# A change to a kernel

A Trainium2 kernel in Tile for eight cores. Each change is traced through the code before it is run; then its result is given, and at the end why.

## The inputs

From the reference program:

~~~python
kernel_name = 'mk_xattn_ffn_d2_seqx_r8_6b52ad'
~~~

The reference program's inputs, by name, type and shape, before any split over the cores:

~~~text
x: bfloat16 [8, 128, 512]
ctx_4096: bfloat16 [8, 128, 512]
L0_xattn_Wt: bfloat16 [128, 128]
L0_xattn_Wp: bfloat16 [128, 128]
L0_xattn_Wg: bfloat16 [128, 128]
L0_xattn_Wz: bfloat16 [128, 16]
L0_xattn_gn_w: bfloat16 [128]
L0_xattn_gn_b: bfloat16 [128]
L0_ffn_weight_q: bfloat16 [512, 512]
L0_ffn_fp8_scales: bfloat16 [2048]
L0_ffn_bias: bfloat16 [512]
L1_xattn_Wq: bfloat16 [1536, 512]
L1_xattn_Wk: bfloat16 [384, 512]
L1_xattn_Wv: bfloat16 [384, 512]
L1_xattn_Wo: bfloat16 [512, 1536]
L1_ffn_kernel: bfloat16 [512, 512]
L1_ffn_bias: bfloat16 [512]
~~~

## The kernel

This version passes the check below.

~~~python
import math
from contextlib import ExitStack
import concourse.bass as bass
import concourse.tile as tile
from concourse import mybir
BF = mybir.dt.bfloat16
F16 = mybir.dt.float16
F32 = mybir.dt.float32
ALU = mybir.AluOpType
ACT = mybir.ActivationFunctionType
AX = mybir.AxisListType
ET = mybir.EngineType
MAGIC = 12582912.0
HB = 1536.0
def input_shard_spec():
    m = ("core_a", "core_b", "hbm")
    return {
        "x": (m, None, None),
        "ctx_4096": (m, None, None),
        "L1_xattn_Wq": (m, None),
        "L1_xattn_Wo": (m, None),
        "L1_ffn_kernel": (None, m),
    }
def kernel(tc, ins, outs):
    nc = tc.nc
    V, A, G, T, S = nc.vector, nc.scalar, nc.gpsimd, nc.tensor, nc.sync
    out = outs[0]
    es = ExitStack()
    with (
        tc.sbuf_pool(name="w", bufs=1) as wp,
        tc.sbuf_pool(name="wk", bufs=4) as sp,
        tc.psum_pool(name="pt", bufs=3) as ptp,
        tc.psum_pool(name="pm", bufs=2) as pmp,
        tc.psum_pool(name="pw", bufs=1) as pwp,
        tc.psum_pool(name="ps", bufs=2) as psp,
        tc.manual_schedule(engines={ET.PE, ET.DVE, ET.Activation, ET.Pool, ET.SP}),
    ):
        def sb(shape, dt, name):
            return wp.tile(shape, dt, name=name)
        def col(name, n=1):
            return wp.tile([128, n], F32, name=name)
        cs = sb([128, 512], BF, "cs")
        xs = sb([128, 512], BF, "xs")
        w0 = {n: sb([128, 128], BF, "n" + n) for n in ("Wp", "Wg", "Wt")}
        wz = sb([128, 16], BF, "wz")
        gnw = sb([128, 1], BF, "gnw")
        gnb = sb([128, 1], BF, "gnb")
        wqn = sb([128, 4, 512], BF, "wqn")
        fsc = sb([128, 4, 4], BF, "fsc")
        b0 = sb([128, 512], BF, "b0")
        b1 = sb([4, 512], BF, "b1")
        wkn = sb([128, 3, 512], BF, "wkn")
        wvn = sb([128, 3, 512], BF, "wvn")
        wqs = sb([96, 2, 512], BF, "wqs")
        wos = sb([128, 768], BF, "wos")
        kns = sb([128, 4, 64], BF, "kns")
        wqt = sb([128, 4, 2, 96], BF, "wqt")
        wot = sb([128, 12, 64], BF, "wot")
        wom = sb([128, 12], F32, "wom")
        womT = sb([128, 8, 12], F32, "womT")
        kdt = sb([128, 4, 64], BF, "kdt")
        wqT = sb([128, 8, 4 * 2 * 96], BF, "wqT")
        woT = sb([128, 8, 12 * 64], BF, "woT")
        kd = sb([128, 8, 4 * 64], BF, "kd")
        evs = [sb([128, 8, 256], BF, f"every{i}") for i in range(2)]
        cc = es.enter_context(tc.collective(replica_groups=[list(range(8))],
                                            shared_outs=[wqT[:], womT[:], woT[:], kd[:], evs[0][:], evs[1][:]], sems=6))
        S.dma_start(out=cs[:], in_=ins["ctx_4096"][0])
        A.dma_start(out=wz[:], in_=ins["L0_xattn_Wz"][:, :])
        A.dma_start(out=w0["Wg"][:], in_=ins["L0_xattn_Wg"][:, :])
        S.dma_start(out=xs[:], in_=ins["x"][0])
        S.dma_start(out=w0["Wp"][:], in_=ins["L0_xattn_Wp"][:, :])
        A.dma_start(out=w0["Wt"][:], in_=ins["L0_xattn_Wt"][:, :])
        nc.scalar.preload_act_table_set("natural_log_exp_and_others")
        S.dma_start(out=fsc[:], in_=ins["L0_ffn_fp8_scales"][:].rearrange("(b p k) -> p b k", p=128, k=4))
        S.dma_start(out=wqn[:], in_=ins["L0_ffn_weight_q"][:, :].rearrange("(b p) k -> p b k", p=128))
        S.dma_start(out=gnw[:], in_=ins["L0_xattn_gn_w"][:].rearrange("(p o) -> p o", o=1))
        S.dma_start(out=wqs[:], in_=ins["L1_xattn_Wq"][:, :].rearrange("(b p) k -> p b k", p=96))
        for h in range(2):
            S.dma_start(out=wos[64 * h:64 * h + 64, :], in_=ins["L1_xattn_Wo"][:, 768 * h:768 * h + 768])
        S.dma_start(out=b0[:], in_=ins["L0_ffn_bias"][:].rearrange("(o n) -> o n", o=1).to_broadcast([128, 512]))
        S.dma_start(out=wkn[:], in_=ins["L1_xattn_Wk"][:, :].rearrange("(b p) k -> p b k", p=128))
        S.dma_start(out=wvn[:], in_=ins["L1_xattn_Wv"][:, :].rearrange("(b p) k -> p b k", p=128))
        wzb = sb([128, 8, 16], BF, "wzb")
        idf = sb([128, 128], F32, "idf")
        gm = sb([128, 8, 16], F32, "gm")
        idb = sb([128, 128], BF, "idb")
        idh = sb([128, 128], F16, "idh")
        wrm = sb([128, 512], BF, "wrm")
        o512 = sb([128, 2], BF, "o512")
        eps = col("eps")
        hb16 = col("hb16")
        vv = sb([128, 2, 4, 97], BF, "vv")
        b4 = sb([128, 512], BF, "b4")
        q4 = sb([128, 128], BF, "q4")
        V.memset(wrm[:], 1.0)
        V.memset(eps[:], 1e-5)
        V.memset(o512[:], 0.0)
        V.memset(o512[0:64, 0:1], 1.0 / 512.0)
        V.memset(o512[64:128, 1:2], 1.0 / 512.0)
        V.memset(hb16[:], HB)
        V.memset(vv[:, :, :, 96:97], 1.0)
        V.memset(b4[:], 0.0)
        V.memset(q4[:], 0.0)
        G.memset(idf[:], 0.0)
        G.affine_select(out=idf[:], in_=idf[:], compare_op=ALU.not_equal, fill=1.0, base=0,
                        pattern=[[-1, 128]], channel_multiplier=1)
        G.memset(gm[:], 1.0 / 16.0)
        G.affine_select(out=gm[:], in_=gm[:], compare_op=ALU.is_ge, fill=0.0, base=0,
                        pattern=[[-16, 8], [0, 16]], channel_multiplier=1)
        G.affine_select(out=gm[:], in_=gm[:], compare_op=ALU.is_ge, fill=0.0, base=15,
                        pattern=[[16, 8], [0, 16]], channel_multiplier=-1)
        G.tensor_tensor(wzb[:], gm[:], wz[:].unsqueeze(1).to_broadcast([128, 8, 16]), ALU.mult)
        G.dma_start(out=gnb[:], in_=ins["L0_xattn_gn_b"][:].rearrange("(p o) -> p o", o=1))
        G.dma_start(out=kns[:], in_=ins["L1_ffn_kernel"][:, :].rearrange("(b p) f -> p b f", p=128))
        G.dma_start(out=b1[:], in_=ins["L1_ffn_bias"][:].rearrange("(o n) -> o n", o=1).to_broadcast([4, 512]))
        V.tensor_copy(idb[:], idf[:])
        V.tensor_copy(idh[:], idf[:])
        gmf = gm[:].rearrange("p a b -> p (a b)")
        def flat(t):
            return t[:].rearrange("p a b -> p (a b)")
        dm = pwp.tile([128, 512], F32, name="pw")
        def warm(n, t=None):
            for _ in range(n):
                T.matmul((t or dm)[:], lhsT=wrm[:, :128], rhs=wrm[:], start=True, stop=True)
        def warm_s(n):
            for _ in range(n):
                T.matmul(dm[:, :128], lhsT=wrm[:, :128], rhs=wrm[:, :128], start=True, stop=True)
        def tr(srcs, dt=BF):
            p = ptp.tile([128, 1024], dt, name="ptp")
            for i, s in enumerate(srcs):
                T.transpose(p[:, i * 128:(i + 1) * 128], s, (idb if dt is BF else idh)[:])
            return p
        nsc = -1.0 / math.sqrt(96.0)
        def bcast(dst, src, j):
            return cc.remote_dma_broadcast_einops(dst[:], src, remote_sem=cc.sems[j], repeat="R p f -> S p R f")
        junk = sb([128, 512], BF, "junk")
        sc_j = sb([128, 512], BF, "scj")
        warm(4)
        cst = col("cst", 6)
        cmv = col("cmv", 2)
        st = col("xst", 6)
        mv = col("xmv", 2)
        csc = sb([128, 512], BF, "csc")
        cmb = sb([128, 1], BF, "cmb")
        wgT = sb([128, 128], BF, "wgT")
        wzT = sb([128, 128], BF, "wzT")
        uT = sb([128, 128], BF, "uT")
        wpT = sb([128, 128], BF, "wpT")
        gsb = sb([128, 512], F32, "gsb")
        xh = sb([128, 512], BF, "xh")
        lx = col("lx")
        rx = col("rx")
        warm_s(5)
        V.bn_stats(cst[:], cs[:])
        V.bn_aggr(cmv[:], cst[:])
        V.bn_stats(st[:], xs[:])
        pz_ = tr([flat(wzb)])
        V.tensor_copy(wzT[:], pz_[:, :128])
        V.tensor_scalar(csc[:], cs[:], cmv[:, 0:1], None, ALU.subtract)
        V.bn_aggr(mv[:], st[:])
        p = tr([w0["Wg"][:]])
        A.copy(wgT[:], p[:, :128])
        V.tensor_copy(cmb[:], cmv[:, 0:1])
        A.activation(lx[:], mv[:, 1:2], ACT.Ln, bias=eps[:])
        p = tr([w0["Wp"][:]])
        warm_s(2)
        pz = psp.tile([128, 128], F32, name="ps")
        T.matmul(pz[:], lhsT=w0["Wt"][:], rhs=wzT[:], start=True, stop=True)
        V.tensor_copy(wpT[:], p[:, :128])
        A.copy(uT[:], pz[:])
        A.activation(rx[:], lx[:], ACT.Exp, scale=-0.5)
        pgg = pmp.tile([128, 512], F32, name="pm")
        T.matmul(pgg[:], lhsT=wgT[:], rhs=cs[:], start=True, stop=True)
        warm_s(1)
        fs32 = col("fs32", 4)
        V.tensor_copy(fs32[:], fsc[:, 2, :])
        V.tensor_scalar(xh[:], xs[:], mv[:, 0:1], rx[:], ALU.subtract, ALU.mult)
        A.copy(gsb[:], pgg[:])
        pwq = ptp.tile([128, 4, 2, 96], BF, name="ptp")
        def q_tr(d):
            for b in range(2):
                T.transpose(pwq[:, d, b, :], wqs[:, b, d * 128:(d + 1) * 128], idb[:96, :96])
        pu = psp.tile([128, 512], F32, name="ps")
        T.matmul(pu[:], lhsT=uT[:], rhs=csc[:], start=True, stop=True)
        pp = pmp.tile([128, 512], F32, name="pm")
        pub = pmp.tile([128, 1], F32, name="pm")
        T.matmul(pub[:], lhsT=uT[:], rhs=cmb[:], start=True, stop=True)
        T.matmul(pp[:], lhsT=wpT[:], rhs=xh[:], start=True, stop=True)
        wd = sb([128, 4, 4, 128], BF, "wd")
        def wd_block(b, eng, k0=0, k1=4):
            eng.tensor_tensor(wd[:, b, k0:k1], wqn[:, b, k0 * 128:k1 * 128].rearrange("p (k c) -> p k c", k=k1 - k0),
                              fsc[:, b, k0:k1].unsqueeze(2).to_broadcast([128, k1 - k0, 128]), ALU.mult)
        umv = col("umv", 4)
        V.memset(umv[:, 1:2], 0.0)
        xsc = sb([128, 512], F32, "xsc")
        G.tensor_tensor(xsc[:], xs[:], csc[:], ALU.add)
        A.activation(sc_j[:], pu[:], ACT.Square, scale=1.0 / math.sqrt(512.0), accum_out=umv[:, 2:3])
        arow = col("arow")
        V.tensor_copy(umv[:, 0:1], pub[:])
        V.tensor_scalar(umv[:, 3:4], umv[:, 0:1], umv[:, 0:1], None, ALU.mult)
        gnw32 = col("gnw32")
        V.scalar_tensor_tensor(junk[:], pp[:], 1.0, gsb[:], ALU.mult, ALU.mult, accum_out=arow[:])
        wd_block(0, G)
        wd_block(1, G)
        def wd2(k):
            A.activation(wd[:, 2, k, :], wqn[:, 2, k * 128:(k + 1) * 128], ACT.Copy, scale=fs32[:, k:k + 1])
        wd2(0)
        warm(2)
        cT = sb([128, 4, 128], BF, "cT")
        pa_ = pmp.tile([128, 1], F32, name="pm")
        pg = psp.tile([128, 2], F32, name="ps")
        T.matmul(pg[:], lhsT=gmf, rhs=umv[:, 0:4:3], start=True, stop=False)
        T.matmul(pg[:], lhsT=gmf, rhs=umv[:, 1:3], start=False, stop=True)
        T.matmul(pa_[:], lhsT=gmf, rhs=arow[:], start=True, stop=True)
        pc = pwp.tile([128, 1024], BF, name="pw")
        for i in range(4):
            T.transpose(pc[:, i * 128:(i + 1) * 128], cs[:, i * 128:(i + 1) * 128], idb[:])
        for d in range(4):
            q_tr(d)
        pom = pmp.tile([128, 12], F32, name="pm")
        for i in range(6):
            T.matmul(pom[:].rearrange("p (h i) -> p i h", h=2)[:, i, :], lhsT=wos[:, i * 128:(i + 1) * 128],
                     rhs=o512[:], start=True, stop=True)
        gs = col("gs", 4)
        at = col("at", 6)
        A.activation(gs[:, 2:3], pg[:, 0:1], ACT.Square)
        wd2(1)
        A.activation(at[:, 0:1], pa_[:], ACT.Square, scale=256.0)
        wd_block(3, V, 0, 2)
        V.tensor_scalar(gs[:, 3:4], pg[:, 1:2], gs[:, 2:3], 0.0, ALU.subtract, ALU.max)
        base = sb([128, 512], F32, "base")
        V.tensor_scalar(base[:], xsc[:], mv[:, 0:1], None, ALU.subtract)
        wd_block(3, V, 2, 4)
        V.tensor_scalar(gnw32[:], gnw[:], 256.0, None, ALU.mult)
        A.activation(at[:, 1:2], at[:, 0:1], ACT.Ln, scale=gs[:, 3:4], bias=eps[:])
        A.activation(at[:, 2:3], at[:, 1:2], ACT.Exp, scale=-0.5)
        al = col("al")
        V.scalar_tensor_tensor(al[:], pa_[:], at[:, 2:3], gnw32[:], ALU.mult, ALU.mult)
        x1b = sb([128, 512], BF, "x1b")
        V.scalar_tensor_tensor(x1b[:], pu[:], al[:], base[:], ALU.mult, ALU.add)
        base2 = sb([128, 512], F32, "base2")
        G.tensor_tensor(base2[:], base[:], b0[:], ALU.add)
        wd2(2)
        wd2(3)
        A.copy(wom[:], pom[:])
        inc_m = bcast(womT, wom[:], 5)
        A.activation(wqt[:].rearrange("p a b c -> p (a b c)"), pwq[:].rearrange("p a b c -> p (a b c)"), ACT.Copy, scale=nsc)
        inc_q = bcast(wqT, wqt[:].rearrange("p a b c -> p (a b c)"), 0)
        wkT = sb([128, 4, 384], BF, "wkT")
        wvT = sb([128, 4, 384], BF, "wvT")
        kT = sb([96, 4, 256], BF, "kT")
        kvs = [(dst, src[:, b, d * 128:(d + 1) * 128]) for dst, src in ((wkT, wkn), (wvT, wvn))
               for d in range(4) for b in range(3)]
        def kv_tr(j):
            return tr([s for _, s in kvs[j * 8:j * 8 + 8]])
        def kv_ev(j, p):
            if j == 0:
                A.copy(flat(wkT)[:, 0:1024], p[:])
            elif j == 1:
                V.tensor_copy(flat(wkT)[:, 1024:1536], p[:, :512])
                A.copy(flat(wvT)[:, 0:512], p[:, 512:])
            else:
                A.copy(flat(wvT)[:, 512:1536], p[:])
        def k_mm(xT, j, hs, eng=None, hold=False):
            pk = pmp.tile([96, 4, 128], F32, name="pm") if j else psp.tile([96, 4, 128], F32, name="ps")
            for i, h in enumerate(hs):
                for d in range(4):
                    T.matmul(pk[:, i, :], lhsT=wkT[:, d, h * 96:(h + 1) * 96], rhs=xT[:, d, :],
                             start=d == 0, stop=d == 3)
            def ev():
                (V.tensor_copy if eng is V else A.copy)(kT[:, hs[0]:hs[-1] + 1, j * 128:(j + 1) * 128], pk[:, :len(hs), :])
            if hold:
                return ev
            ev()
        pvs = []
        def vv_ev(eng=V):
            pv, j = pvs.pop()
            (A.copy if eng is A else V.tensor_copy)(vv[:, j, :, 0:96], pv[:])
        def vv_mm(xT, j, eng, ev=True):
            pv = pmp.tile([128, 4, 96], F32, name="pm") if j else psp.tile([128, 4, 96], F32, name="ps")
            for d in range(4):
                T.matmul(pv[:].rearrange("p a b -> p (a b)"), lhsT=xT[:, d, :], rhs=wvT[:, d, :], start=d == 0, stop=d == 3)
            pvs.append((pv, j))
            if ev:
                vv_ev(eng)
        wdT = sb([128, 4, 512], BF, "wdT")
        pwd = [ptp.tile([128, 2, 4, 128], BF, name="ptp") for _ in range(2)]
        for bs_ in ((0, 2, 3), (1,)):
            for k2 in range(2):
                for b in bs_:
                    for k in range(2):
                        T.transpose(pwd[k2][:, k, b, :], wd[:, b, k2 * 2 + k, :], idb[:])
        A.copy(wdT[:, 0:2, :].rearrange("p a b -> p (a b)"), pwd[0][:].rearrange("p a b c -> p (a b c)"))
        V.tensor_copy(wdT[:, 2:4, :].rearrange("p a b -> p (a b)"), pwd[1][:].rearrange("p a b c -> p (a b c)"))
        p0 = pmp.tile([128, 1024], BF, name="pm")
        po_ = pmp.tile([128, 12, 64], BF, name="pm")
        def wo_tr(a, b):
            for i in range(a, b):
                T.transpose(po_[:].rearrange("p (h i) r -> p i h r", h=2)[:, i], wos[:, i * 128:(i + 1) * 128], idb[:])
        pass
        p = tr([x1b[:, i * 128:(i + 1) * 128] for i in range(4)])
        x1T = sb([128, 4, 128], BF, "x1T")
        V.tensor_copy(flat(x1T), p[:, :512])
        V.tensor_copy(gs[:, 0:1], pg[:, 0:1])
        for i in range(8):
            T.transpose(p0[:, i * 128:(i + 1) * 128], kvs[i][1], idb[:])
        wo_tr(0, 1)
        py = psp.tile([128, 512], F32, name="ps")
        for k in range(4):
            T.matmul(py[:], lhsT=x1T[:, k, :], rhs=wdT[:, k, :], start=k == 0, stop=k == 3)
        ssq = col("ssq", 3)
        A.activation(sc_j[:], x1b[:], ACT.Square, accum_out=ssq[:, 0:1])
        A.activation(ssq[:, 1:2], ssq[:, 0:1], ACT.Ln, scale=1.0 / 512, bias=eps[:])
        r1 = col("r1")
        A.activation(r1[:], ssq[:, 1:2], ACT.Exp, scale=-0.5)
        A.copy(flat(cT), pc[:, :512])
        U16 = mybir.dt.uint16
        kab = sb([128, 4, 64], BF, "kab")
        km = sb([128, 3, 64], BF, "km")
        am = wp.tile([64, 3], F32, name="am")
        kt = sb([128, 4, 64], F32, "kt")
        dg = wp.tile([128, 128], F32, name="dg")
        onf = wp.tile([128, 128], F32, name="onf")
        G.memset(onf[:], 1.0)
        G.memset(dg[:], 0.0)
        kR = sb([128, 2, 64], F32, "kR")
        def kq_a0():
            V.tensor_scalar(kab[:].bitcast(U16), kns[:].bitcast(U16), 0x7FFF, None, ALU.bitwise_and)
            V.tensor_tensor(km[:, 1:3, :], kab[:, 0:2, :], kab[:, 2:4, :], ALU.max)
            V.tensor_tensor(km[:, 0, :], km[:, 1, :], km[:, 2, :], ALU.max)
        def kq_a1():
            pk_ = ptp.tile([128, 128], BF, name="ptp")
            T.transpose(pk_[:], km[:, 0:2, :].rearrange("p a b -> p (a b)"), idb[:])
            V.tensor_reduce(am[:, 0:1], pk_[:64], axis=AX.X, op=ALU.max)
            V.tensor_scalar(am[:, 1:2], am[:, 0:1], 1e-30, 1.0 / 127.0, ALU.max, ALU.mult)
        def kq_a2():
            V.reciprocal(am[:, 2:3], am[:, 1:2])
            for j in range(2):
                G.tensor_scalar(dg[:64, j * 64:j * 64 + 64], idf[:64, :64], am[:, 1 + j:2 + j], 0.0, ALU.mult, ALU.add)
        def kq_b():
            pR = ptp.tile([128, 128], F32, name="ptp")
            T.matmul(pR[:], lhsT=onf[:], rhs=dg[:], start=True, stop=True)
            A.copy(kR[:].rearrange("p a b -> p (a b)"), pR[:])
            G.tensor_tensor(kt[:], kns[:], kR[:, 1, :].unsqueeze(1).to_broadcast([128, 4, 64]), ALU.mult)
            G.tensor_scalar(kt[:], kt[:], 1.0, MAGIC, ALU.mult, ALU.add)
            G.tensor_scalar(kt[:], kt[:], -MAGIC, 1.0, ALU.add, ALU.mult)
            G.tensor_tensor(kdt[:], kt[:], kR[:, 0, :].unsqueeze(1).to_broadcast([128, 4, 64]), ALU.mult)
        x1p = sb([128, 512], F32, "x1p")
        V.scalar_tensor_tensor(x1p[:], pu[:], al[:], base2[:], ALU.mult, ALU.add)
        kq_a0()
        kv_ev(0, p0)
        p1 = kv_tr(1)
        p2 = kv_tr(2)
        wo_tr(1, 6)
        x2 = sb([128, 512], F32, "x2")
        bmv = col("bmv", 6)
        V.scalar_tensor_tensor(x2[:], py[:], r1[:], x1p[:], ALU.mult, ALU.add, accum_out=bmv[:, 2:3])
        V.tensor_copy(flat(wkT)[:, 1024:1536], p1[:, :512])
        V.tensor_scalar(bmv[:, 3:4], bmv[:, 2:3], bmv[:, 2:3], -1.0 / (512.0 * 512.0), ALU.mult, ALU.mult)
        V.tensor_scalar(bmv[:, 0:1], bmv[:, 2:3], 1.0 / 512, None, ALU.mult)
        V.tensor_scalar(bmv[:, 4:5], bmv[:, 3:4], eps[:], None, ALU.add)
        A.activation(sc_j[:], x2[:], ACT.Square, accum_out=bmv[:, 5:6])
        l2 = col("l2")
        r2 = col("r2")
        A.activation(l2[:], bmv[:, 5:6], ACT.Ln, scale=1.0 / 512, bias=bmv[:, 4:5])
        A.activation(r2[:], l2[:], ACT.Exp, scale=-0.5)
        V.tensor_copy(flat(wvT)[:, 0:512], p1[:, 512:])
        kq_a1()
        kc_ev = k_mm(cT, 0, [0, 1, 2, 3], None, True)
        A.copy(flat(wvT)[:, 512:1536], p2[:])
        bq = sb([4, 512], F32, "bq")
        bh = sb([4, 512], BF, "bh")
        bl = sb([4, 512], BF, "bl")
        bs = sb([4, 3], F32, "bs")
        def kw_bias(i):
            if i == 0:
                V.tensor_reduce(bs[:, 2:3], b1[:], axis=AX.X, op=ALU.max, apply_absolute_value=True)
                return
            V.tensor_scalar(bs[:, 0:1], bs[:, 2:3], 1e-30, 1.0 / 32767.0, ALU.max, ALU.mult)
            V.reciprocal(bs[:, 1:2], bs[:, 0:1])
            G.tensor_scalar(bq[:], b1[:], bs[:, 1:2], MAGIC, ALU.mult, ALU.add)
            G.tensor_scalar(bq[:], bq[:], -MAGIC, bs[:, 0:1], ALU.add, ALU.mult)
            G.tensor_copy(bh[:], bq[:])
            G.tensor_scalar(bl[:], bh[:], idf[:4, 1:2], 0.0, ALU.mult, ALU.add)
            G.tensor_tensor(b4[:4], bq[:], bl[:], ALU.subtract)
        x2h = sb([128, 512], BF, "x2h")
        x2l = sb([128, 512], BF, "x2l")
        x2d = sb([128, 512], F32, "x2d")
        nm2 = col("nm2")
        V.tensor_scalar(nm2[:], bmv[:, 2:3], -1.0 / 512, None, ALU.mult)
        G.tensor_scalar(x2h[:], x2[:], 1.0, nm2[:], ALU.mult, ALU.add)
        G.tensor_tensor(x2d[:], x2[:], x2h[:], ALU.subtract)
        G.tensor_scalar(x2l[:], x2d[:], 1.0, nm2[:], ALU.mult, ALU.add)
        x2n = sb([128, 512], BF, "x2n")
        xT2 = sb([128, 4, 128], BF, "xT2")
        pxs = []
        pv0 = psp.tile([128, 4, 96], F32, name="ps")
        def pv_mm(d):
            T.matmul(pv0[:].rearrange("p a b -> p (a b)"), lhsT=cT[:, d, :], rhs=wvT[:, d, :], start=d == 0, stop=d == 3)
        for j in range(2):
            h = slice(256 * j, 256 * j + 256)
            V.tensor_scalar(x2n[:, h], x2[:, h], bmv[:, 0:1], r2[:], ALU.subtract, ALU.mult)
            pxs.append(tr([x2n[:, i * 128:(i + 1) * 128] for i in range(2 * j, 2 * j + 2)]))
            if j == 0:
                pv_mm(0)
        kq_a2()
        V.tensor_copy(flat(xT2)[:, 0:256], pxs[0][:, :256])
        A.copy(flat(xT2)[:, 256:512], pxs[1][:, :256])
        pv_mm(1)
        pv_mm(2)
        kc_ev()
        pvs.append((pv0, 0))
        cc.wait_inc(cc.sems[5], inc_m, acquire=[womT[:]])
        wobm = col("wobm", 12)
        V.tensor_reduce(wobm[:], womT[:].rearrange("p r k -> p k r"), axis=AX.X, op=ALU.add)
        cc.wait_inc(cc.sems[0], inc_q, acquire=[wqT[:]])
        R = col("R", 4)
        G.tensor_tensor(R[:, 0:1], umv[:, 0:1], gs[:, 0:1], ALU.subtract)
        G.tensor_tensor(R[:, 0:1], R[:, 0:1], al[:], ALU.mult)
        G.tensor_tensor(R[:, 1:2], mv[:, 0:1], gnb[:], ALU.add)
        G.tensor_tensor(R[:, 1:2], R[:, 1:2], cmv[:, 0:1], ALU.add)
        G.tensor_tensor(R[:, 2:3], R[:, 1:2], R[:, 0:1], ALU.add)
        qT = sb([96, 16, 128], BF, "qT")
        osb = sb([128, 16, 96], BF, "osb")
        of = flat(osb)
        oT = sb([128, 12, 128], BF, "oT")
        mn = col("mn", 16)
        rs = col("rs", 16)
        def q_half(g, u, eng):
            pq = ptp.tile([96, 2, 128], F32, name="ptp")
            for i in range(2):
                h = g * 4 + u * 2 + i
                for d in range(4):
                    o = (d * 2 + h % 2) * 96
                    T.matmul(pq[:, i, :], lhsT=wqT[:, h // 2, o:o + 96], rhs=xT2[:, d, :], start=d == 0, stop=d == 3)
            (V.tensor_copy if eng is V else A.copy)(qT[:, g * 4 + u * 2:g * 4 + u * 2 + 2, :], pq[:])
        def q_mm(g, eng=None):
            pq = pmp.tile([96, 4, 128], F32, name="pm")
            for i in range(4):
                h = g * 4 + i
                for d in range(4):
                    o = (d * 2 + h % 2) * 96
                    T.matmul(pq[:, i, :], lhsT=wqT[:, h // 2, o:o + 96], rhs=xT2[:, d, :], start=d == 0, stop=d == 3)
            (V.tensor_copy if eng is V else A.copy)(qT[:, g * 4:g * 4 + 4, :], pq[:])
        Ps, PTs = {}, {}
        def s_half(g, u, mid=None):
            if u == 0:
                Ps[g] = sp.tile([128, 4, 256], BF, name="P")
            ps = psp.tile([128, 2, 256], F32, name="ps")
            for i in range(2):
                T.matmul(ps[:, i, :], lhsT=qT[:, g * 4 + u * 2 + i, :], rhs=kT[:, g, :], start=True, stop=True)
            h0 = g * 4 + u * 2
            V.tensor_reduce(mn[:, h0:h0 + 2], ps[:], axis=AX.X, op=ALU.min)
            if mid:
                mid()
            for i in range(2):
                A.activation(Ps[g][:, u * 2 + i, :], ps[:, i, :], ACT.Exp, bias=mn[:, h0 + i:h0 + i + 1], scale=-1.0)
        def s_mm(g):
            s_half(g, 0)
            s_half(g, 1)
        def p_tr(g, both=False):
            P = Ps[g]
            PT = sp.tile([128, 8, 128], BF, name="PT")
            hv = [(i, s) for i in range(4) for s in range(2)]
            if both:
                for e, h in ((V.tensor_copy, 0), (A.copy, 4)):
                    p = tr([P[:, i, s * 128:(s + 1) * 128] for i, s in hv[h:h + 4]])
                    e(flat(PT)[:, h * 128:h * 128 + 512], p[:, :512])
            else:
                p = tr([P[:, i, s * 128:(s + 1) * 128] for i, s in hv])
                V.tensor_copy(flat(PT), p[:])
            PTs[g] = PT
        def v_mm(g, mid=None):
            PT = PTs[g]
            po = pmp.tile([128, 4, 97], F32, name="pm")
            for i in range(4):
                for s in range(2):
                    T.matmul(po[:, i, :], lhsT=PT[:, i * 2 + s, :], rhs=vv[:, s, g, :], start=s == 0, stop=s == 1)
            V.reciprocal(rs[:, g * 4:g * 4 + 4], po[:, :, 96])
            if mid:
                mid()
            V.tensor_tensor(osb[:, g * 4:g * 4 + 4, :], po[:, :, 0:96],
                            rs[:, g * 4:g * 4 + 4].unsqueeze(2).to_broadcast([128, 4, 96]), ALU.mult)
        def o_tr(g):
            p = tr([of[:, i * 128:(i + 1) * 128] for i in range(3 * g, 3 * g + 3)])
            A.copy(oT[:, 3 * g:3 * g + 3, :].rearrange("p a b -> p (a b)"), p[:, :384])
        def w_mm(g):
            for j in range(2):
                for k in range(3 * g, 3 * g + 3):
                    T.matmul(pw[j][:, :256].rearrange("p (r n) -> p r n", r=4), lhsT=oT[:, k, :],
                             rhs=woT[:, 4 * j:4 * j + 4, k * 64:(k + 1) * 64], start=False, stop=k == 11)
        pk0 = pmp.tile([96, 128], F32, name="pm")
        for d in range(4):
            if d == 2:
                pv_mm(3)
            T.matmul(pk0[:], lhsT=wkT[:, d, 0:96], rhs=xT2[:, d, :], start=d == 0, stop=d == 3)
        V.tensor_copy(kT[:, 0, 128:256], pk0[:])
        vv_ev(A)
        V.tensor_tensor(wot[:], po_[:], wobm[:].unsqueeze(2).to_broadcast([128, 12, 64]), ALU.subtract)
        inc_o = bcast(woT, flat(wot), 1)
        q_half(0, 0, A)
        q_half(0, 1, V)
        HV = (slice(0, 256), slice(256, 512))
        pw = [pwp.tile([128, 257], F32, name="pw")]
        V.memset(pw[0][:, 256:257], 127e-30)
        def res_mm(j, lo):
            T.matmul(pw[j][:, :256], lhsT=idb[:], rhs=(x2l if lo else x2h)[:, HV[j]], start=not lo, stop=False)
        s_half(0, 0)
        k_mm(xT2, 1, [1], A)
        s_half(0, 1)
        q_half(1, 0, V)
        q_half(1, 1, V)
        k_mm(xT2, 1, [2, 3], V)
        s_half(1, 0, kq_b)
        inc_k = bcast(kd, flat(kdt), 2)
        s_half(1, 1)
        p_tr(0)
        q_half(2, 0, V)
        q_half(2, 1, V)
        kw_bias(0)
        q_half(3, 0, A)
        s_half(2, 0, lambda: q_half(3, 1, A))
        s_half(2, 1)
        kw_bias(1)
        p_tr(1)
        vv_mm(xT2, 1, A)
        s_half(3, 0)
        res_mm(0, 0)
        res_mm(0, 1)
        s_half(3, 1)
        v_mm(0)
        pw.append(psp.tile([128, 256], F32, name="ps"))
        p_tr(2, True)
        v_mm(1)
        res_mm(1, 0)
        res_mm(1, 1)
        o_tr(0)
        p_tr(3, True)
        v_mm(2)
        cc.wait_inc(cc.sems[1], inc_o, acquire=[woT[:]])
        cc.wait_inc(cc.sems[2], inc_k, acquire=[kd[:]])
        w_mm(0)
        o_tr(1)
        v_mm(3)
        wob = sb([128, 12], BF, "wob")
        V.tensor_copy(wob[:], wobm[:])
        o_tr(2)
        w_mm(1)
        o_tr(3)
        w_mm(2)
        w_mm(3)
        pm3 = pmp.tile([128, 1], F32, name="pm")
        for k in range(12):
            T.matmul(pm3[:], lhsT=oT[:, k, :], rhs=wob[:, k:k + 1], start=k == 0, stop=k == 11)
        c = col("c", 16)
        ca = col("ca", 5)
        cb = col("cb")
        cb2 = col("cb2")
        dm2 = psp.tile([128, 512], F32, name="ps")
        warm(5, dm2)
        pf = [pmp.tile([128, 257], F32, name="pm")]
        V.memset(pf[0][:, 256:257], 127e-30)
        V.tensor_reduce(c[:, 4:5], pw[0][:], axis=AX.X, op=ALU.max, apply_absolute_value=True)
        A.activation(sc_j[:, :256], pw[0][:, :256], ACT.Square, accum_out=ca[:, 0:1])
        A.activation(cb2[:], ca[:, 0:1], ACT.Identity, scale=1.0 / 512, bias=eps[:])
        V.tensor_reduce(c[:, 5:6], pw[1][:], axis=AX.X, op=ALU.max, apply_absolute_value=True)
        A.activation(sc_j[:, 256:], pw[1][:, :256], ACT.Square, accum_out=cb[:])
        V.tensor_scalar(c[:, 6:7], c[:, 4:5], c[:, 5:6], 1.0 / 127.0, ALU.max, ALU.mult)
        V.reciprocal(c[:, 7:8], c[:, 6:7])
        xr = sb([128, 512], F16, "xr")
        V.tensor_scalar(xr[:, HV[0]], pw[0][:, :256], c[:, 7:8], HB, ALU.mult, ALU.add)
        A.activation(xr[:, HV[1]], pw[1][:, :256], ACT.Identity, scale=c[:, 7:8], bias=hb16[:])
        A.activation(ca[:, 1:2], cb[:], ACT.Ln, scale=1.0 / 512, bias=cb2[:])
        A.activation(ca[:, 2:3], ca[:, 1:2], ACT.Exp, scale=0.5)
        A.activation(q4[:, 0:2], ca[:, 2:3].to_broadcast([128, 2]), ACT.Copy, scale=c[:, 7:8])
        xT3 = sb([128, 4, 128], BF, "xT3")
        for j in range(2):
            p = tr([xr[:, i * 128:(i + 1) * 128] for i in range(2 * j, 2 * j + 2)], F16)
            V.tensor_scalar(flat(xT3)[:, HV[j]], p[:, :256], HB, None, ALU.subtract)
        pf.append(pmp.tile([128, 256], F32, name="pm"))
        def f_mm(j, ks):
            for k in ks:
                T.matmul(pf[j][:, :256].rearrange("p (r n) -> p r n", r=4), lhsT=xT3[:, k, :],
                         rhs=kd[:, 4 * j:4 * j + 4, k * 64:(k + 1) * 64], start=k == 0, stop=False)
        def f_bias(j):
            T.matmul(pf[j][:, :256], lhsT=qr[:], rhs=b4[:, HV[j]], start=False, stop=True)
        f_mm(0, (0, 1))
        pq4 = ptp.tile([128, 128], BF, name="ptp")
        T.transpose(pq4[:], q4[:], idb[:])
        qr = sb([128, 128], BF, "qr")
        A.copy(qr[:], pq4[:])
        A.activation(ca[:, 4:5], ca[:, 1:2], ACT.Exp, scale=-0.5)
        A.activation(ca[:, 3:4], ca[:, 4:5], ACT.Copy, scale=c[:, 6:7])
        f_mm(0, (2, 3))
        f_mm(1, (0, 1))
        f_bias(0)
        f_mm(1, (2, 3))
        f_bias(1)
        V.tensor_scalar(R[:, 3:4], pm3[:], bmv[:, 0:1], R[:, 2:3], ALU.add, ALU.add)
        x3p = sb([128, 512], F32, "x3p")
        for j in range(2):
            A.activation(x3p[:, HV[j]], pw[j][:, :256], ACT.Identity, bias=R[:, 3:4])
        ym = col("ym", 6)
        for j in range(2):
            V.tensor_reduce(ym[:, j:j + 1], pf[j][:], axis=AX.X, op=ALU.max, apply_absolute_value=True)
        V.tensor_scalar(ym[:, 3:4], ym[:, 0:1], ym[:, 1:2], 1.0 / 127.0, ALU.max, ALU.mult)
        V.reciprocal(ym[:, 2:3], ym[:, 3:4])
        V.tensor_scalar(ym[:, 4:5], ym[:, 3:4], ca[:, 3:4], None, ALU.mult)
        yr = sb([128, 512], mybir.dt.int8, "yr")
        V.tensor_scalar(yr[:, HV[0]], pf[0][:, :256], ym[:, 2:3], None, ALU.mult)
        A.activation(yr[:, HV[1]], pf[1][:, :256], ACT.Copy, scale=ym[:, 2:3])
        incs = []
        for j in range(2):
            mine = sb([128, 256], BF, f"mine{j}")
            V.scalar_tensor_tensor(mine[:], yr[:, HV[j]], ym[:, 4:5], x3p[:, HV[j]], ALU.mult, ALU.add)
            incs.append(bcast(evs[j], mine[:], 3 + j))
        def store(j):
            for r in range(2):
                (S if r else A).dma_start(out=out[4 * r:4 * r + 4, :, HV[j]].rearrange("r p f -> p r f"),
                                          in_=evs[j][:, 4 * r:4 * r + 4, :])
        for j in range(2):
            cc.wait_inc(cc.sems[3 + j], incs[j], acquire=[evs[j][:]])
            if j == 1:
                es.close()
            store(j)
~~~

## The check

Each version is built for the chip and then run in the instruction-level simulator with its race detector on. The run must end, and the outputs must be finite and agree with the reference within bounds. A version can fail by a data race, a semaphore race, a deadlock, NaN or inf, wrong values, a read of memory that it has not written, or a refusal by the build. The simulator fills memory that was never written with NaN and refuses most reads of bytes that still belong to an earlier tile. Tile gives a tile its slot at its first write; tiles of one tag take their slots in the order in which the code first writes them, while other ready work may be reordered; a deadlock over slots is found when the kernel is built.

## Change 1, to the kernel above

~~~diff
--- before.py
+++ after.py
@@ -206,6 +206,7 @@
         def wd2(k):
             A.activation(wd[:, 2, k, :], wqn[:, 2, k * 128:(k + 1) * 128], ACT.Copy, scale=fs32[:, k:k + 1])
         wd2(0)
+        wd2(1)
         warm(2)
         cT = sb([128, 4, 128], BF, "cT")
         pa_ = pmp.tile([128, 1], F32, name="pm")
@@ -218,14 +219,10 @@
             T.transpose(pc[:, i * 128:(i + 1) * 128], cs[:, i * 128:(i + 1) * 128], idb[:])
         for d in range(4):
             q_tr(d)
-        pom = pmp.tile([128, 12], F32, name="pm")
-        for i in range(6):
-            T.matmul(pom[:].rearrange("p (h i) -> p i h", h=2)[:, i, :], lhsT=wos[:, i * 128:(i + 1) * 128],
-                     rhs=o512[:], start=True, stop=True)
         gs = col("gs", 4)
         at = col("at", 6)
         A.activation(gs[:, 2:3], pg[:, 0:1], ACT.Square)
-        wd2(1)
+        wd2(2)
         A.activation(at[:, 0:1], pa_[:], ACT.Square, scale=256.0)
         wd_block(3, V, 0, 2)
         V.tensor_scalar(gs[:, 3:4], pg[:, 1:2], gs[:, 2:3], 0.0, ALU.subtract, ALU.max)
@@ -241,8 +238,22 @@
         V.scalar_tensor_tensor(x1b[:], pu[:], al[:], base[:], ALU.mult, ALU.add)
         base2 = sb([128, 512], F32, "base2")
         G.tensor_tensor(base2[:], base[:], b0[:], ALU.add)
-        wd2(2)
         wd2(3)
+        wdT = sb([128, 4, 512], BF, "wdT")
+        pwd = [ptp.tile([128, 2, 4, 128], BF, name="ptp") for _ in range(2)]
+        def wd_tr(b, k2):
+            for k in range(2):
+                T.transpose(pwd[k2][:, k, b, :], wd[:, b, k2 * 2 + k, :], idb[:])
+        for b in (0, 2, 3):
+            wd_tr(b, 0)
+        pom = pmp.tile([128, 12], F32, name="pm")
+        for i in range(6):
+            T.matmul(pom[:].rearrange("p (h i) -> p i h", h=2)[:, i, :], lhsT=wos[:, i * 128:(i + 1) * 128],
+                     rhs=o512[:], start=True, stop=True)
+        for b in (0, 3, 2):
+            wd_tr(b, 1)
+        wd_tr(1, 0)
+        wd_tr(1, 1)
         A.copy(wom[:], pom[:])
         inc_m = bcast(womT, wom[:], 5)
         A.activation(wqt[:].rearrange("p a b c -> p (a b c)"), pwq[:].rearrange("p a b c -> p (a b c)"), ACT.Copy, scale=nsc)
@@ -284,13 +295,6 @@
             pvs.append((pv, j))
             if ev:
                 vv_ev(eng)
-        wdT = sb([128, 4, 512], BF, "wdT")
-        pwd = [ptp.tile([128, 2, 4, 128], BF, name="ptp") for _ in range(2)]
-        for bs_ in ((0, 2, 3), (1,)):
-            for k2 in range(2):
-                for b in bs_:
-                    for k in range(2):
-                        T.transpose(pwd[k2][:, k, b, :], wd[:, b, k2 * 2 + k, :], idb[:])
         A.copy(wdT[:, 0:2, :].rearrange("p a b -> p (a b)"), pwd[0][:].rearrange("p a b c -> p (a b c)"))
         V.tensor_copy(wdT[:, 2:4, :].rearrange("p a b -> p (a b)"), pwd[1][:].rearrange("p a b c -> p (a b c)"))
         p0 = pmp.tile([128, 1024], BF, name="pm")
~~~

### Trace

1. Hunks, in order.
 - Hunk 1 adds `wd2(1)` after `wd2(0)`: ScalarE writes `wd[:, 2, 1, :]` with scale `fs32[:, 1:2]`.
 - Hunk 2 removes the `pom` tile and its six matmuls (tag "pm") from after `q_tr`, and turns the old `wd2(1)` into `wd2(2)`.
 - Hunk 3 drops the later `wd2(2)`, keeps `wd2(3)`, moves up `wdT` and the two `pwd` tiles (tag "ptp"), defines `wd_tr`, and issues the transposes with `pom` between them.
 - Hunk 4 removes the old `wdT`, `pwd` and transpose loop. The two evacuations into `wdT` stay.

2. Coverage of `wd2`. Calls are now 0, 1 (before `warm(2)`), 2 (after the Square into `gs[:, 2:3]`) and 3 (after `base2`). Each k in 0..3 occurs once, so all four blocks of `wd[:, 2]` are written. The scale comes from `V.tensor_copy(fs32[:], fsc[:, 2, :])`, which stands well above. `wqn` is loaded by a DMA at the top. The call has the same form as before, with an SBUF input, a `[128, 1]` F32 scale and a BF output in SBUF, all legal for ScalarE.

3. Coverage of the transposes. The old loop made b in {0,2,3} for k2 = 0 and 1, then b = 1 for k2 = 0 and 1, with k in 0..1: 4 * 2 * 2 = 16. The new order is (0,0), (2,0), (3,0); `pom`; (0,1), (3,1), (2,1); (1,0), (1,1). That is 8 calls of 2, again 16. First trip: `wd_tr(0, 0)` writes `pwd[0][:, 0, 0, :]` and `pwd[0][:, 1, 0, :]` from `wd[:, 0, 0]` and `wd[:, 0, 1]`. Middle trip: `wd_tr(3, 1)` writes `pwd[1][:, 0..1, 3]` from `wd[:, 3, 2..3]`. Last: `wd_tr(1, 1)` writes `pwd[1][:, 0..1, 1]` from `wd[:, 1, 2..3]`. Every (k, b) cell of both tiles is filled before `A.copy(wdT[:, 0:2, :]...)` and its V twin, so no unwritten PSUM is evacuated.

4. Are all `wd` sources written earlier in the code than their first read? `wd_block(0, G)` and `wd_block(1, G)` stand before `wd2(0)`. `wd_block(3, V, 0, 2)` and `(3, V, 2, 4)` stand before `al`. `wd2(3)` stands directly above `wdT`. All precede the first `wd_tr`, so each read has a recorded writer, and the dependency tracking generates the cross-engine waits. The moved names also resolve: `idb` and `wd` exist, and `pwd` is bound before `wd_tr` is called.

5. Slots of "ptp", three buffers. First writes run wzb transpose, Wg, Wp, `pwq`, `pwd[0]`, `pwd[1]`, x1b transpose, the same sequence as before the change. `pwq` takes the slot freed by `V.tensor_copy(wzT...)`. `pwd[0]` and `pwd[1]` need the ones freed by `A.copy(wgT...)` and `V.tensor_copy(wpT...)`, both far above. The x1b transpose then needs one of `pwq`, `pwd[0]`, `pwd[1]` freed; `pwq` is freed by the `wqt` activation. On ScalarE that sits behind `wd2(3)` and `A.copy(wom[:], pom[:])`. What these need is examined next.

6. Could `A.copy(wom[:], pom[:])` and TensorE wait on each other? TensorE reaches `pom` after `wd_tr(0,0)`, `wd_tr(2,0)`, `wd_tr(3,0)`. Those need `wd_block(0, G)`, `wd2(0)`, `wd2(1)` and `wd_block(3, V, 0, 2)`. Both ScalarE calls precede the wom copy on its queue, and the V block waits for nothing derived from `pom`. After `pom`, `wd_tr(2, 1)` needs `wd2(2)` and `wd2(3)`, also ahead of the wom copy. Thus ScalarE needs only a TensorE instruction whose inputs are all DMA loads or earlier ScalarE, VectorE or GpSimd work. The circle does not form.

7. The chain behind `wd2(3)`: the Ln into `at[:, 1:2]` needs `gs[:, 3:4]` from V, which needs `gs[:, 2:3]` from ScalarE and `pg` from TensorE. `pg` is issued before the transposes. `wd2(2)` now sits between the two Squares and needs nothing but `fs32` and `wqn`. V's `wd_block(3, ...)` has no `pom` input either. This chain drains without the moved instructions.

8. Slots of "pm", two buffers. First writes: `pgg`, `pub`, `pp`, `pa_`, `pom`, `p0`, `po_`; `pom` still follows `pa_` and precedes `p0`. When `pom` is first written, `pub` was freed by the copy into `umv[:, 0:1]`, and `pp` is freed by the `arow` instruction, which is above `wd_block(0, G)`. Then `p0` needs `pa_`, last read by the `al` instruction on V, and `po_` needs `pom`, read by the wom copy. Neither reader depends on `p0` or `po_`. Order and releases hold.

9. PSUM bits and banks. Each `pom` matmul is `start=True, stop=True`; a later start clears bits, not data, as the Trainium skill states under PSUM, and no column is accumulated afterwards. `pom` lies in its own "pm" bank between transposes that write "ptp" banks. A `pwd` tile is 2 * 4 * 128 bf16 = 2048 B, one bank. The transposes write full 128-column unit-step runs, so each pair is an aligned word; interleaving with `pom` changes no bank's content. No group is open in those banks.

10. Engine overlap on a bank: `pwd` is read only after both `wd_tr(1, ...)`, by separate engines on separate tiles. `pg` and `pa_` readers are unchanged, and `pc` stays in "pw" until the `cT` copy.

11. Collectives. `inc_m = bcast(womT, wom[:], 5)` and `inc_q` keep their code order and their sources' writers. The removed blocks held no explicit waits. The engine behind the broadcast is not printed; if it is GpSimd, `wd_block(0, G)` and `wd_block(1, G)` are still ahead of it, so TensorE's inputs do not queue behind the broadcast.

12. Space: `wdT` is moved, not added, and no new tile exists, so SBUF and the eight PSUM banks are unchanged.

13. Weighing: no fault was found. The riskiest new access is the `pom` matmul set placed behind the `wd` transposes while ScalarE waits on it in order; it is closed by `wd2(3)` standing before `A.copy(wom[:], pom[:])`. The arithmetic is identical, only its order differs. The forecast is a pass.

Verdict before the run: it passes the check (chance of passing: 93 in 100).

### Result

The version passed the check.

## Why change 1 passed

A near version produced NaN or inf:

~~~text
concourse.bass_interp.WorkerFailure: Worker process crashed during simulation: 1 (exit code 1), 2 (exit code 1), 3 (exit code 1), 4 (exit code 1), 5 (exit code 1), 6 (exit code 1), 7 (exit code 1), 8 (exit code 1)
Worker 1 raised bass_rust.NonfiniteError: ptp_313 has 16384 nan elements, 12.5%
(The other workers' errors are in this exception's `raised`, and on stderr.)
~~~

From that version to this one:

~~~diff
--- before.py
+++ after.py
@@ -239,4 +239,5 @@
         base2 = sb([128, 512], F32, "base2")
         G.tensor_tensor(base2[:], base[:], b0[:], ALU.add)
+        wd2(3)
         wdT = sb([128, 4, 512], BF, "wdT")
         pwd = [ptp.tile([128, 2, 4, 128], BF, name="ptp") for _ in range(2)]
@@ -254,5 +255,4 @@
         wd_tr(1, 0)
         wd_tr(1, 1)
-        wd2(3)
         A.copy(wom[:], pom[:])
         inc_m = bcast(womT, wom[:], 5)
~~~

The change moves the `wd` transposes ahead of `A.copy(wom[:], pom[:])`, so each must still come after the write of the block it reads. The tightest case is `wd_tr(2, 1)`: its k = 1 transpose reads `wd[:, 2, 3, :]`, and only `wd2(3)` writes that block. This version has `wd2(3)` just before the `wdT` tile, ahead of every `wd_tr`, so the tracked dependency makes TensorE wait for ScalarE.

The near version differs only in putting `wd2(3)` after `wd_tr(1, 1)`. The read then precedes the write in the code. No write-to-read wait exists; the write follows the read instead. The transpose takes bytes never written, which the simulator holds as NaN.

The message fits by size: 16384 = 128 * 128 elements, and at 12.5% the tile has 131072 = 128 * 1024, the size of a `pwd` tile (a bf16 tile of `tr` has it too). One of its eight 128-column blocks is bad. By the code this is `pwd[1][:, 1, 2, :]`, the only block transposed from an unwritten source; the message names the tile only as `ptp_313`. The rule comes from the code's order and the simulator's NaN fill. The near version on a chip is not run.

The trace in hindsight. The forecast was right. Step 4 decided it: `wd2(3)` stands directly above `wdT`, before the first `wd_tr`.

Step 13 names as closing line "`wd2(3)` standing before `A.copy(wom[:], pom[:])`". That line does not close the wait on `pom`: the transposes ahead of `pom` need only `wd2(0)` and `wd2(1)` from ScalarE, as step 6 says. The near version has that order too and failed, by NaN; what counts is `wd2(3)` before `wd_tr(2, 1)`.

Step 10 says "`pwd` is read only after both `wd_tr(1, ...)`". The copy of `pwd[0]` depends only on `wd_tr(1, 0)`; separate tiles keep it safe.

The counts in steps 2, 3 and 9 (four calls, 16 transposes, 2048 B) hold. Step 11 leaves the broadcast's engine open because it is not printed. The pass agrees with steps 5 and 8: a deadlock over slots would have been found when the kernel was built.

To carry over. When transposes of a buffer filled block by block are moved earlier, match each transpose to the call that writes its block and check that this call comes first in the code; a later write gives no wait.
